# A change to a kernel

A Trainium2 kernel in raw Bass. Each change is traced through the code before it is run; then its result is given, and at the end why.

## The inputs

From the reference program:

~~~python
kernel_name = 'mk_gnn_resnorm_d4_gnn_r8_6d6cba'
~~~

The reference program's inputs, by name, type and shape:

~~~text
x: float32 [6250, 128]
src: int32 [106250]
dst: int32 [106250]
edge_attr_16: float32 [106250, 16]
edge_attr_4: float32 [106250, 4]
edge_attr_64: float32 [106250, 64]
node_vec1: float32 [6250, 1]
L0_gnn_Wl0: float32 [128, 256]
L0_gnn_bl0: float32 [256]
L0_gnn_Wr0: float32 [128, 256]
L0_gnn_g0: float32 [256]
L0_gnn_b0: float32 [256]
L0_gnn_Wl1: float32 [256, 256]
L0_gnn_bl1: float32 [256]
L0_gnn_Wr1: float32 [256, 256]
L0_gnn_g1: float32 [256]
L0_gnn_b1: float32 [256]
L0_gnn_Wp: float32 [256, 128]
L0_gnn_bp: float32 [128]
L2_gnn_W_sc0: float32 [32, 32]
L2_gnn_W_sc1: float32 [32, 32]
L2_gnn_W_l1_0: float32 [32, 32]
L2_gnn_W_l1_1: float32 [32, 32]
L2_gnn_W_fc1: float32 [64, 64]
L2_gnn_W_fc2: float32 [64, 128]
L2_gnn_W_l2_A0: float32 [32, 32]
L2_gnn_W_l2_B0: float32 [32, 32]
L2_gnn_W_l2_C1: float32 [32, 32]
L2_gnn_W_l2_D1: float32 [32, 32]
L2_gnn_W_l3_A: float32 [32, 1]
L2_gnn_W_l3_B: float32 [32, 1]
L3_gnn_W_ep: float32 [16, 16]
L3_gnn_b_ep: float32 [16]
L3_gnn_W_lin: float32 [128, 128]
L3_gnn_W_edge: float32 [16, 128]
L3_gnn_att_src: float32 [4, 32]
L3_gnn_att_dst: float32 [4, 32]
L3_gnn_att_edge: float32 [4, 32]
L3_gnn_bias: float32 [128]
L3_gnn_ln_g: float32 [128]
L3_gnn_ln_b: float32 [128]
~~~

## The kernel

This version passes the check below. Parts that the changes do not touch are left out, as marked.

~~~python
from contextlib import ExitStack
import numpy as np
import concourse.bass as bass
from concourse import mybir
F32 = mybir.dt.float32
I32 = mybir.dt.int32
BF16 = mybir.dt.bfloat16
ALU = mybir.AluOpType
ACT = mybir.ActivationFunctionType
AX_X = mybir.AxisListType.X
P = 128
N = 6250
E = 106250
D = 128
TILES = -(-N // P)
NP = TILES * P
ETILES = -(-E // P)
# ... lines 18 to 23 left out
SLOTS = 2 * U
CREDIT = 4 * U
BODIES = -(-(ETILES + TILES) // U)
STEPS = BODIES * U
EROWS = 7 * P
EP = EROWS * P
# ... lines 30 to 33 left out
EB = 1024
EBP = BODIES * EB
RUN = 32
EF = 5
G = 7
GROUPS = TILES // G
R = 4
CBODY = RUN // R
MAXB = E // R + 2
XW = 132
HW = 136
BIG = 1.0e30
# ... lines 46 to 51 stand in the diff
    def __init__(self, nc, ctx, prefix=""):
        self.nc, self.prefix, self.taken = nc, prefix, []
        ctx.callback(self.clear)
    def clear(self):
# ... lines 56 to 60 left out
class Chain:
    def __init__(self, eng, sem, base=0, took=None):
        self.eng, self.sem, self.base, self.n, self.took = eng, sem, base, 0, took
    def put(self, ins):
        ins.then_inc(self.sem, 1)
        self.n += 1
    def sync(self):
        self.eng.wait_ge(self.sem, self.base + self.n)
        if self.took is not None:
            self.eng.sem_inc(self.took, 1)
    def __call__(self, ins):
        self.put(ins)
        self.sync()
def build(nc, a, out):
    ctx = ExitStack()
    def dram(name, shape, dt=F32):
        return nc.dram_tensor(name, shape, dt).ap()
    with ctx:
        def sb(name, shape, dt=F32, where=ctx):
            return where.enter_context(nc.sbuf_tensor(name, shape, dt))
# ... lines 81 to 97 left out
        s = {
            "srcS": sb("srcS", [P, EROWS], I32),
            "dstS": sb("dstS", [P, EROWS]),
            "iota": sb("iota", [P, P]),
            "ident": sb("ident", [P, P]),
            "ones": sb("ones", [P, P]),
            "part": sb("part", [P, 1]),
            "eighth": sb("eighth", [P, 8]),
            "stepE": sb("stepE", [1, EROWS], I32),
            "stepT": sb("stepT", [1, EROWS // 4], I32),
            "rank": sb("rank_i", [P, TILES], I32),
            "sval": sb("sval", [P, TILES, 4], I32),
            "perm": sb("perm", [P, TILES], I32),
# ... lines 111 to 116 stand in the diff
        moebius(nc, a, t, s)
        equivariant(nc, a, t, s)
        gat(nc, a, t, s, out)
    return nc
def eights(eng, work):
    with eng.Fori(0, BODIES // 4) as i:
# ... lines 123 to 141 left out
    return dve.tensor_tensor(onehot[:, 4 * half:4 * half + 4], broadcast(s["iota"][:], four, 1),
                             broadcast(s["dstS"][:, bass.ds(4 * b, 4)], four, 2), ALU.is_equal)
def setup(nc, a, t, s):
    with ExitStack() as ctx:
        def sb(name, shape, dt=F32):
            return ctx.enter_context(nc.sbuf_tensor(name, shape, dt))
        sem = Semaphores(nc, ctx)
# ... lines 149 to 156 left out
        junk = sb("junk", [P, ETILES + 1])
# ... lines 158 to 208 left out
        own = sem("setup_dve")
# ... lines 210 to 228 left out
        block = ctx.enter_context(nc.Block())
        @block.sync
        def _(sp):
# ... lines 232 to 260 left out
        def _(pool):
# ... lines 262 to 280 left out
        def _(pe):
# ... lines 282 to 303 left out
        def _(dve):
# ... lines 305 to 311 left out
            do.put(dve.tensor_copy(s["iota"][:], iota_i[:]))
            do.put(dve.tensor_copy(part_f[:], part_i[:]))
            do(dve.tensor_copy(step_f[:], step_i[:]))
            do.put(dve.tensor_scalar(tri[:], s["iota"][:], part_f[:], None, ALU.is_gt))
# ... lines 316 to 340 left out
            for i in range(TILES):
                do(dve.tensor_scalar(junk[:, 0:P], drow[:, i, :], node_f[:, i:i + 1], 0.0, ALU.is_lt, ALU.add,
                                     accum_out=cnt[:, i:i + 1]))
# ... lines 344 to 350 left out
            do(dve.tensor_tensor(bnd[:], bnd_i[:], s["iota"][0:1, 0:TILES], ALU.add))
# ... lines 352 to 379 left out
            do(dve.tensor_tensor(oh[:], broadcast(s["iota"][:], [P, TILES, P], 1), broadcast(key[:], [P, TILES, P], 2), ALU.is_equal))
# ... lines 381 to 388 left out
            for b in range(-(-TILES // 4)):
                tiles = slice(4 * b, min(4 * b + 4, TILES))
# ... lines 391 to 400 left out
class LayerNorm:
    def __init__(self, ctx, nc, new_sem, name):
        sb = lambda n, shape: ctx.enter_context(nc.sbuf_tensor(f"{name}_ln_{n}", shape, F32))
        sem = lambda n: new_sem(f"ln_{n}")
        self.stats, self.mv = sb("stats", [P, G, 6]), sb("mv", [P, G, 2])
        self.var, self.std, self.junk = sb("var", [P, G]), sb("std", [P, G]), sb("junk", [P, D])
        self.own, self.var_ready, self.std_ready = sem("own"), sem("var_ready"), sem("std_ready")
        self.free, self.ready, self.took = sem("free"), sem("ready"), sem("took")
# ... lines 409 to 417 left out
    def group(self, dve, g, v, out, sumsq=False):
        per_group = 3 * G + 1 + G * sumsq
        do = Chain(dve, self.own, g * per_group)
        rows = [v[:, bass.ds(g * G + u, 1)].rearrange("p o d -> p (o d)") for u in range(G)]
# ... lines 422 to 436 left out
        if sumsq:
            for u in range(G):
                do(dve.tensor_tensor_reduce(out=self.junk[:], in0=out(g, u)[:, 0:D], in1=out(g, u)[:, 0:D],
                                            scale=1.0, scalar=0.0, op0=ALU.mult, op1=ALU.add,
                                            accum_out=out(g, u)[:, D:D + 1]))
        dve.sem_inc(self.ready, 1)
        assert do.n == per_group
def sage(nc, a, t, s):
    with ExitStack() as ctx:
        yT = ctx.enter_context(nc.sbuf_tensor("yT", [P, 2, NP], F32))
# ... lines 447 to 449 left out
def sage_layer(nc, a, t, s, yT, rcb, layer):
    W = (D, HID)[layer]
    KB = W // P
    with ExitStack() as ctx:
        def sb(name, shape, dt=F32):
            return ctx.enter_context(nc.sbuf_tensor(f"{name}{layer}", shape, dt))
        sem = Semaphores(nc, ctx, f"sage{layer}_")
        ps = ctx.enter_context(nc.psum_tensor(f"ps{layer}", [P, 8, 512], F32))
        agg = sb("agg", [P, KB, NP])
        rows = sb("rows", [P, SLOTS, 3 * W], BF16)
# ... lines 460 to 470 left out
        scale = sb("scale", [P, 2])
        shift = sb("shift", [P, 2])
        if layer == 0:
# ... lines 474 to 486 left out
            own = xT[:].unsqueeze(1)
        else:
# ... lines 489 to 493 left out
            x1 = sb("x1row", [P, G, XW])
            own = yT
            sback = sb("sback", [P, TILES, 4], I32)
            dmax = sb("dmax", [P, TILES])
# ... lines 498 to 500 left out
        took = sem("took")
        gathered = [sem(f"gathered{u}_") for u in range(SLOTS)]
# ... lines 503 to 518 left out
        stored = [sem(f"stored{u}_") for u in range(G)]
        x_in = [sem(f"x_in{u}_") for u in range(G)]
        w1d_zero = sem("w1d_zero")
        w_in = sem("w_in")
        es_in = [sem(f"es_in{b}_") for b in range(BUFS)]
        e4_ready = sem("e4_ready")
        h_psum, h_ready, w_psum, w_ready = sem("h_psum"), sem("h_ready"), sem("w_psum"), sem("w_ready")
        w_out = [sem(f"w_out{b}_") for b in range(BUFS)]
        ea_in = [sem(f"ea_in{b}_") for b in range(BUFS)]
# ... lines 528 to 530 left out
        erow_ready = sem("erow_ready")
        erow_out = [sem(f"erow_out{b}_") for b in range(BUFS)]
        wa_ready = sem("wa_ready")
        wa_own = sem("wa_own")
# ... lines 535 to 540 stand in the diff
        def _(sp):
            if layer:
                sp.sem_inc(ln.free, 1)
                sp.dma_start(sback[:], t["srt"].rearrange("(t p) f -> p t f", p=P)).then_inc(sorted_in, 16)
            sp.wait_ge(w1d_zero, 2)
            for h in range(2):
                half = slice(64 * h, 64 * h + 64)
                sp.dma_start(w1d[half, half], a["L2_gnn_W_fc1"]).then_inc(w_in, 16)
# ... lines 549 to 553 left out
            def store_w(k, h):
                sp.wait_ge(w_ready, k + 2)
                sp.sem_inc(took, 1)
                sp.wait_ge(e4_ready, k + 1)
                sp.sem_inc(took, 1)
# ... lines 559 to 620 left out
        def _(pool):
            table = t["xs"] if layer == 0 else t["ys"]
            for n in range(STEPS):
                if n % 4 == 0 and n >= SLOTS:
                    pool.wait_ge(step_done, n + 4 + CREDIT - SLOTS)
                pool.indirect_dma_start(rows[:, n % SLOTS, :], None, table,
                                        bass.IndirectOffsetOnAxis(ap=s["srcS"][:, n:n + 1], axis=0)).then_inc(gathered[n % SLOTS], 16)
            if layer == 0:
                for n in range(TILES):
                    pool.indirect_dma_start(t["srt"][:, :], bass.IndirectOffsetOnAxis(ap=s["rank"][:, n:n + 1], axis=0),
                                            s["sval"][:, n, :], None).then_inc(sorted_out, 16)
                pool.wait_ge(sorted_out, 16 * TILES)
# ... lines 633 to 638 stand in the diff
                act.wait_ge(h_psum, k + 1)
                act.activation(hT[:], ps[:, 5, 0:2 * P], ACT.Silu, scale=1.0 / 8).then_inc(h_ready, 1)
                act.wait_ge(w_psum, k + 1)
                if not isinstance(i, int) or i > 0:
                    act.wait_ge(w_out[h], 16 * i)
                act.activation(wrow[:, h, :, 0:D], ps[:, 7, :].rearrange("p (n d) -> p n d", n=WB), ACT.Copy,
                               scale=SILU_NORM / 8).then_inc(w_ready, 1)
# ... lines 646 to 655 left out
            act.activation(scale[:], scale[:], ACT.Sqrt).then_inc(std_ready, 1)
# ... lines 657 to 667 left out
        def _(pe):
# ... lines 669 to 671 left out
            def steps(k, i, h, lo, hi):
                for u in range(lo, hi):
# ... lines 674 to 679 left out
                    for f in range(KB):
                        for part in range(3):
                            at = part * W + f * P
# ... lines 683 to 686 left out
            def group(k, i, h):
# ... lines 688 to 738 left out
        def _(dve):
# ... lines 740 to 743 left out
            if layer == 0:
# ... lines 745 to 747 left out
                do(dve.tensor_reduce(wa1[:], wedge[:].rearrange("p (h c) -> p h c", h=4), AX_X, ALU.add))
# ... lines 749 to 752 left out
                dve.sem_inc(erow_ready, 1)
            if layer:
                do = Chain(dve, order_own)
# ... lines 756 to 761 stand in the diff
            dve.memset(agg[:], 0.0).then_inc(agg_zero, 1)
            dve.wait_ge(agg_zero, 1)
            dve.sem_inc(added, 4)
            def add(k, u, tile):
# ... lines 766 to 768 left out
                into = agg[:, :, bass.ds(tile * P, P)]
                dve.tensor_tensor(into, into, ps[:, u % 4, 0:W].rearrange("p (k n) -> p k n", n=P),
                                  ALU.add).then_inc(added, 1)
            def compare(b, half):
                dve.wait_ge(step_done, 4 * b + 4 + CREDIT - U)
                one_hot(dve, s, onehot, b, half).then_inc(onehot_ready, 1)
            def group(k, i, h):
                last = isinstance(k, int) and k == BODIES - 1
                later = not isinstance(i, int) or i > 0
                for u in range(U):
                    if u % 4 == 0:
                        tiles = node_tiles(dve, s, 2 * k + u // 4)
# ... lines 781 to 792 left out
                if layer == 0:
# ... lines 794 to 798 left out
                    dve.tensor_copy(erow[:, h, :, 0], ea[:, h, P:SIDE16].bitcast(I32)).then_inc(erow_ready, 1)
            compare(0, 0)
            fours(dve, group)
            do = Chain(dve, stats_own)
# ... lines 803 to 805 left out
                do.put(dve.tensor_tensor(agg[:, k], agg[:, k], rcb[:], ALU.mult))
            do.sync()
            dve.sem_inc(agg_ready, 1)
# ... lines 809 to 815 stand in the diff
                    do(dve.tensor_scalar(grow_i[:, 1], grow_i[:, 0], bits, None, ALU.logical_shift_right))
                    do(dve.tensor_copy(grow[:, 2], grow_i[:, 1]))
                    do(dve.tensor_tensor_scan(grow[:, 3], s["ones"][0:1, 0:GROUPS], grow[:, 2], 0.0, ALU.mult, ALU.add))
                    do(dve.tensor_tensor(grow[:, 4], grow[:, 3], grow[:, 2], ALU.subtract))
                    do.put(dve.tensor_copy(s["rounds"][:, 2 * n], grow[:, 2]))
                    do(dve.tensor_copy(s["rounds"][:, 2 * n + 1], grow[:, 4]))
                do = Chain(dve, stats_own, KB)
# ... lines 823 to 856 left out
class Rounds:
    def __init__(self, ctx, nc, sem, s, name, edge_table, table, width, fields):
        sb = lambda n, shape, dt=F32: ctx.enter_context(nc.sbuf_tensor(f"{name}_{n}", shape, dt))
        self.name, self.s, self.edge_table, self.table, self.fields = name, s, edge_table, table, fields
        self.at = sb("at", [P, G])
# ... lines 862 to 864 left out
        self.idx = sb("idx", [P, R, G], I32)
        self.rows = sb("rows", [P, R, G, width])
        self.pool_group, self.pool_chunk, self.pool_round = sem("pool_group"), sem("pool_chunk"), sem("pool_round")
        self.raw_in = sem("raw_in")
        self.raw_free, self.edges_ready = sem("raw_free"), sem("edges_ready")
        self.round_done, self.took = sem("round_done"), sem("took")
        self.gathered = [sem(f"gathered{r}") for r in range(R)]
    def group(self, eng, g):
        return [eng.value_load(self.s["rounds"][0:1, n, bass.ds(g, 1)], min_val=0, max_val=MAXB) for n in range(4)]
    def bodies(self, eng, limit, c, q):
        eng.reg_alu(limit, c * CBODY + CBODY, q, ALU.min)
        return c * CBODY, eng.snap(limit).with_bounds(min_val=0, max_val=MAXB)
    def gather(self, pool):
        limit = pool.alloc_register(f"{self.name}_chunk_end")
        with pool.Fori(0, GROUPS) as g:
            q, q_before, chunks, c_before = self.group(pool, g)
            do = Chain(pool, self.pool_group, g, self.took)
            do(pool.tensor_copy(self.at[:], self.s["sptr"][:, bass.ds(g * G, G)]))
            with pool.Fori(0, chunks) as c:
# ... lines 884 to 896 left out
                lo, hi = self.bodies(pool, limit, c, q)
                with pool.Fori(lo, hi) as j:
                    place = pool.snap((j - lo) * R).with_bounds(min_val=0, max_val=RUN - R)
                    for r in range(R):
                        n = (q_before + j) * R + r + 1
                        pool.wait_ge(self.round_done, n)
                        pool.sem_inc(self.took, 1)
                        if r % 2 == 0:
# ... lines 905 to 907 left out
                            pool.wait_ge(self.pool_round, (q_before + j) * (R // 2) + r // 2 + 1)
                            pool.sem_inc(self.took, 1)
                        for u in range(G):
                            pool.indirect_dma_start(
                                self.rows[:, r, u, :], None, self.table,
                                bass.IndirectOffsetOnAxis(ap=self.idx[:, r, u:u + 1], axis=0)).then_inc(self.gathered[r], 16)
    def unpack(self, dve, ci):
        dve.wait_ge(self.raw_in, (ci + 1) * (16 * G))
# ... lines 916 to 965 stand in the diff
                pool.indirect_dma_start(t["x2"][:, :], bass.IndirectOffsetOnAxis(ap=s["perm"][:, n:n + 1], axis=0),
                                        fold[:, n, :], None).then_inc(scattered, 16)
# ... lines 968 to 1098 stand in the diff
                for u in range(G):
                    n = g * G + u
                    do.put(dve.tensor_tensor_reduce(out=junk[:, u], in0=fold[:, n], in1=fold[:, n], scale=1.0, scalar=0.0,
                                                    op0=ALU.mult, op1=ALU.add, accum_out=arg[:, n:n + 1]))
                    do.put(dve.tensor_tensor_reduce(out=junk[:, G + u], in0=fold[:, n], in1=xd[:, n, 0:D], scale=1.0, scalar=0.0,
                                                    op0=ALU.mult, op1=ALU.add, accum_out=xy[:, n:n + 1]))
# ... lines 1105 to 1144 left out
def equivariant(nc, a, t, s):
    MC = 320
    with ExitStack() as ctx:
        def sb(name, shape, dt=F32):
            return ctx.enter_context(nc.sbuf_tensor(f"eq_{name}", shape, dt))
        sem = Semaphores(nc, ctx, "eq_")
# ... lines 1151 to 1165 left out
        m2 = sb("m2", [P, 3, D + 1])
# ... lines 1167 to 1173 left out
        own = sem("own")
# ... lines 1175 to 1178 left out
        gathered = [sem(f"gathered{u}") for u in range(SLOTS)]
# ... lines 1180 to 1184 left out
        block = ctx.enter_context(nc.Block())
        @block.sync
        def _(sp):
# ... lines 1188 to 1200 left out
            for d in range(3):
                at = 32 + 32 * d
# ... lines 1203 to 1206 left out
                n, at = ((1, 96), (2, 0), (2, 32))[d]
# ... lines 1208 to 1216 left out
            with sp.Fori(0, QUADS // 4) as i:
                for r in range(4):
                    q = 4 * i + r
                    tiles = node_tiles(sp, s, q)
# ... lines 1221 to 1235 left out
        def _(pool):
            pool.wait_ge(f_all, 1)
            for n in range(STEPS):
                q = n // 4
                if n % 4 == 0 and q >= 4:
                    pool.wait_ge(msg_ready, q - 3 + 2)
                pool.indirect_dma_start(frow[:, n % SLOTS, :], None, t["f"],
                                        bass.IndirectOffsetOnAxis(ap=s["srcS"][:, n:n + 1], axis=0)).then_inc(gathered[n % SLOTS], 16)
        @block.scalar
        def _(act):
            act.sem_inc(pb_ready, 4)
            with act.Fori(0, QUADS // 4) as i:
                for r in range(4):
                    act.wait_ge(msg_ready, 4 * i + r + 1)
                    for u in range(4):
                        slot = 4 * r + u
                        act.wait_ge(w_row_in[slot], 16 * i + 16)
                        for f in range(4):
                            lo = 0 if f == 0 else 64
# ... lines 1255 to 1262 left out
        def _(pe):
# ... lines 1264 to 1315 left out
            do(dve.tensor_scalar(rowscale[:], s["part"][:], 32.0, 1.0 / 3.0 ** 0.5 - 1.0, ALU.is_ge, ALU.mult))
# ... lines 1317 to 1362 left out
            def turn(i, r, ahead):
                q = 4 * i + r
                nxt, nr = q + 2, (r + 2) % 4
                tiles = node_tiles(dve, s, q)
                for u in range(4):
                    add(q, r, u, tiles[u])
                    if ahead and u < 3:
                        message(u, nxt, i + (r + 2) // 4, nr)
                if ahead:
                    one_hots(nxt, nr)
# ... lines 1373 to 1428 left out
def gat(nc, a, t, s, out):
    NEG = 0.2
    heads, cols = 4, D // 4
    with ExitStack() as ctx:
        def sb(name, shape, dt=F32):
            return ctx.enter_context(nc.sbuf_tensor(f"gt_{name}", shape, dt))
        sem = Semaphores(nc, ctx, "gt_")
# ... lines 1436 to 1444 left out
        rd = Rounds(ctx, nc, sem, s, "gt", t["edge"], t["h"], HW, EF)
# ... lines 1446 to 1453 left out
        den = sb("den", [P, G, heads])
        acc = sb("acc", [P, G, D])
        prod = sb("prod", [P, 2, G, D])
        valid = sb("valid", [P, 2, G])
        limit_ = sb("limit", [P, 2, G])
        dg = sb("dg", [P, G])
        rdeg = sb("rdeg", [P, G])
        kk = sb("kk", [P, 2])
        x_in, w_in, own = sem("x_in"), sem("w_in"), sem("own")
        xt_psum, xt_ready, h_psum, h_ready = sem("xt_psum"), sem("xt_ready"), sem("h_psum"), sem("h_ready")
        w_ready, h_out, nodes_in = sem("w_ready"), sem("h_out"), sem("nodes_in")
        grp, bod, end = sem("group_own"), sem("body_own"), sem("end_own")
        below_ready, ex_ready = sem("below_ready"), sem("ex_ready")
        scattered = sem("scattered")
        block = ctx.enter_context(nc.Block())
        H_OUT = 16 * (2 * GROUPS + 1)
        @block.sync
        def _(sp):
            sp.dma_start(x3[:], t["x3"].rearrange("(t p) d -> p t d", p=P)).then_inc(x_in, 16)
            sp.dma_start(wc[:, 0:D], a["L3_gnn_W_lin"]).then_inc(w_in, 16)
            for n, name in enumerate(("att_src", "att_dst")):
                sp.dma_start(att[:, n], a["L3_gnn_" + name].rearrange("h c -> (h c)").partition_broadcast(P)).then_inc(w_in, 16)
            for tile, name in ((bias, "bias"), (gain, "ln_g"), (shift, "ln_b")):
                sp.dma_start(tile[:], a["L3_gnn_" + name].partition_broadcast(P)).then_inc(w_in, 16)
            by_group = t["h"].rearrange("(g u p) f -> g p u f", p=P, u=G)
            own_by_group = t["hx"].rearrange("(g u p) f -> g p u f", p=P, u=G)
            sp.wait_ge(x_in, 16)
            sp.dma_start(t["hx"].rearrange("(t p) f -> p t f", p=P)[:, :, HW:HW + D], x3[:]).then_inc(h_out, 16)
            for g in range(GROUPS):
                sp.wait_ge(h_ready, G * (g + 1))
                rows = hrow[:, g * G:(g + 1) * G]
                sp.dma_start(by_group[g], rows).then_inc(h_out, 16)
                sp.dma_start(own_by_group[g][:, :, 0:HW], rows).then_inc(h_out, 16)
        @block.gpsimd
        def _(pool):
            pool.wait_ge(h_out, H_OUT)
            for n in range(TILES):
                pool.indirect_dma_start(own_row[:, n, :], None, t["hx"],
                                        bass.IndirectOffsetOnAxis(ap=s["perm"][:, n:n + 1], axis=0)).then_inc(nodes_in, 16)
            rd.gather(pool)
            for n in range(TILES):
                real = min(P, N - n * P)
                if n % G == 0:
                    pool.wait_ge(ln[1].ready, n // G + 1)
                pool.indirect_dma_start(out[:, :], bass.IndirectOffsetOnAxis(ap=s["perm"][0:real, n:n + 1], axis=0),
                                        res[0:real, n, :], None).then_inc(scattered, 16)
            pool.wait_ge(scattered, 16 * TILES)
        @block.scalar
        def _(act):
            with act.Fori(0, GROUPS) as g:
                q, q_before, chunks, c_before = rd.group(act, g)
                with act.Fori(0, q) as j:
                    for half in range(2):
                        act.wait_ge(below_ready, (q_before + j) * 2 + g + half + 1)
                        act.activation(ex[:], below[:], ACT.Exp).then_inc(ex_ready, 1)
                act.wait_ge(below_ready, (q_before + q) * 2 + g + 1)
                act.activation(ex[:], below[:], ACT.Exp).then_inc(ex_ready, 1)
            with act.Fori(0, GROUPS) as g:
                for k in range(2):
                    ln[k].scalar_group(act, g)
        @block.tensor
        def _(pe):
            pe.wait_ge(x_in, 16)
            def project(n):
                pe.wait_ge(xt_ready, n + 1)
                if n >= 2:
                    pe.wait_ge(h_ready, n - 1)
                pe.matmul(ps[:, 2 + n % 2, 0:HW], xt[:, n % 2], wc[:], start=True, stop=True).then_inc(h_psum, 1)
            for n in range(TILES):
                if n >= 2:
                    pe.wait_ge(xt_ready, n - 1)
                pe.transpose(ps[:, n % 2, 0:P], x3[:, n], s["ident"][:]).then_inc(xt_psum, 1)
                if n == 1:
                    pe.wait_ge(w_ready, 1)
                if n:
                    project(n - 1)
            project(TILES - 1)
# ... lines 1531 to 1565 left out
                do.put(dve.tensor_copy(dg[:], s["sdeg"][:, mine]))
# ... lines 1567 to 1667 left out
    src = pad(v["src"], (EP + EB,))
# ... lines 1669 to 1697 left out
~~~

## The check

Each version is built for the chip and then run in the instruction-level simulator with its race detector on. The run must end, and the outputs must be finite and agree with the reference within bounds. A version can fail by a data race, a semaphore race, a deadlock, NaN or inf, wrong values, a read of memory that it has not written, or a refusal by the build. The simulator fills memory that was never written with NaN and refuses most reads of bytes that still belong to an earlier tile.

## Change 1, to the kernel above

~~~diff
--- before.py
+++ after.py
@@ -46,6 +46,11 @@
 WB = U // 2
 WTILES = 2 * BODIES * WB
 QUADS = STEPS // 4
+SPAN = 48
+SIZES = (2, 7, 8, 10, 9, 13)
+NG = len(SIZES)
+UPTO = tuple(sum(SIZES[:g + 1]) for g in range(NG))
+PART = tuple(slice(UPTO[g] - SIZES[g], UPTO[g]) for g in range(NG))
 WW = D + 4
 SILU_NORM = 1.679
 class Semaphores:
@@ -111,6 +116,17 @@
             "sdeg": sb("sdeg", [P, TILES]),
             "sptr": sb("sptr", [P, TILES]),
             "rounds": sb("rounds", [1, 4, GROUPS], I32),
+            "eptr": sb("eptr", [P, TILES]),
+            "base": sb("base", [P, 1]),
+            "span_deg": sb("span_deg", [P, TILES]),
+            "span_at": sb("span_at", [P, TILES], I32),
+            "span_src": sb("span_src", [P, TILES, SPAN + 2 * NG + 2], I32),
+            "tile_max": sb("tile_max", [1, TILES]),
+            "turns": sb("turns", [1, 8], I32),
+            "spans": sb("spans", [1, 1], I32),
+            "plan": sb("plan", [P, TILES]),
+            "plan_q": sb("plan_q", [1, 4, 8]),
+            "plan_i": sb("plan_i", [1, 2, 8], I32),
         }
         setup(nc, a, t, s)
         sage(nc, a, t, s)
@@ -535,6 +551,7 @@
         sorted_out, sorted_in, order_own = sem("sorted_out"), sem("sorted_in"), sem("order_own")
         deg_ready, dmax_ready = sem("deg_ready"), sem("dmax_ready")
         edge_w_in = sem("edge_w_in")
+        plan_ready, span_in = sem("plan_ready"), sem("span_in")
         block = ctx.enter_context(nc.Block())
         n_in = 16 * 7
         @block.sync
@@ -633,6 +650,10 @@
             else:
                 pool.wait_ge(deg_ready, 1)
                 pool.partition_all_reduce(dmax[:], s["sdeg"][:], P, bass.bass_isa.ReduceOp.max).then_inc(dmax_ready, 1)
+                pool.wait_ge(plan_ready, 1)
+                for n in range(TILES):
+                    span_sources(pool, a, s, n).then_inc(span_in, 16)
+                pool.wait_ge(span_in, 16 * TILES)
         @block.scalar
         def _(act):
             def prepare(k, i, h):
@@ -756,6 +777,9 @@
                 dve.wait_ge(sorted_in, 16)
                 do.put(dve.tensor_copy(s["perm"][:], sback[:, :, 0]))
                 do.put(dve.tensor_scalar(s["sptr"][:], sback[:, :, 1], float(EF), None, ALU.mult))
+                do.put(dve.tensor_copy(s["eptr"][:], sback[:, :, 1]))
+                do.put(dve.memset(s["base"][:], 0.0))
+                do.put(dve.memset(s["span_src"][:], 0))
                 do(dve.tensor_copy(s["sdeg"][:], sback[:, :, 2]))
                 dve.sem_inc(deg_ready, 1)
                 order_n = do.n
@@ -809,7 +833,11 @@
             if layer:
                 do = Chain(dve, order_own, order_n)
                 dve.wait_ge(dmax_ready, 1)
+                do.put(dve.tensor_copy(s["tile_max"][:], dmax[0:1, :]))
                 do(dve.tensor_reduce(grow[:, 0], dmax[0:1, :].rearrange("o (g t) -> o g t", t=G), AX_X, ALU.max))
+                count_spans(dve, do, s)
+                plan_span(dve, do, s)
+                dve.sem_inc(plan_ready, 1)
                 for n, (extra, bits) in enumerate(((R - 1, 2), (R * CBODY - 1, 5))):
                     do(dve.tensor_scalar(grow[:, 1], grow[:, 0], float(extra), None, ALU.add))
                     do(dve.tensor_copy(grow_i[:, 0], grow[:, 1]))
@@ -916,50 +944,125 @@
         dve.tensor_copy(self.edges[:], self.raw[:, :, :, 0:self.fields]).then_inc(self.edges_ready, 1)
         dve.wait_ge(self.edges_ready, ci + 1)
         dve.sem_inc(self.raw_free, 1)
+def count_spans(dve, do, s):
+    q = s["plan_q"]
+    magic = 1.5 * 2.0 ** 23
+    do(dve.tensor_reduce(q[:, 0, 0:1], s["tile_max"][:], AX_X, ALU.max))
+    do(dve.tensor_scalar(q[:, 0, 0:1], q[:, 0, 0:1], float(SPAN - 1), 1.0 / SPAN, ALU.add, ALU.mult))
+    do(dve.tensor_scalar(q[:, 0, 0:1], q[:, 0, 0:1], 0.5 / SPAN - 0.5, magic, ALU.add, ALU.add))
+    do(dve.tensor_scalar(q[:, 0, 0:1], q[:, 0, 0:1], -magic, 1.0, ALU.add, ALU.max))
+    do(dve.tensor_copy(s["spans"][:], q[:, 0, 0:1]))
+def plan_span(dve, do, s):
+    q, qi, base = s["plan_q"], s["plan_i"], s["base"]
+    do(dve.tensor_scalar(s["span_deg"][:], s["sdeg"][:], base[:], 0.0, ALU.subtract, ALU.max))
+    do.put(dve.tensor_scalar(s["span_deg"][:], s["span_deg"][:], float(SPAN), None, ALU.min))
+    do(dve.tensor_scalar(s["plan"][:], s["eptr"][:], base[:], float(EBP - SPAN), ALU.add, ALU.min))
+    do.put(dve.tensor_copy(s["span_at"][:], s["plan"][:]))
+    for g in range(NG):
+        do.put(dve.tensor_reduce(q[:, 0, g:g + 1], s["tile_max"][:, PART[g]], AX_X, ALU.max))
+    do.sync()
+    do(dve.tensor_scalar(q[:, 0, 0:NG], q[:, 0, 0:NG], base[0:1], 0.0, ALU.subtract, ALU.max))
+    do(dve.tensor_scalar(q[:, 0, 0:NG], q[:, 0, 0:NG], float(SPAN), 1.0, ALU.min, ALU.add))
+    do(dve.tensor_copy(qi[:, 0, 0:NG], q[:, 0, 0:NG]))
+    do(dve.tensor_scalar(qi[:, 1, 0:NG], qi[:, 0, 0:NG], 1, None, ALU.logical_shift_right))
+    do(dve.tensor_copy(q[:, 1, 0:NG], qi[:, 1, 0:NG]))
+    do(dve.tensor_scalar(q[:, 1, 0:NG], q[:, 1, 0:NG], 1.0, None, ALU.max))
+    for g in range(NG - 2, -1, -1):
+        do(dve.scalar_tensor_tensor(q[:, 1, g:g + 1], q[:, 1, g + 1:g + 2], 1.0, q[:, 1, g:g + 1], ALU.add, ALU.max))
+    do(dve.tensor_copy(s["turns"][:, 0:NG], q[:, 1, 0:NG]))
+PLAN_OPS = 4 + NG + 6 + (NG - 1) + 1
+def span_sources(pool, a, s, n):
+    return pool.indirect_dma_start(s["span_src"][:, n, 0:SPAN], None, a["src"].rearrange("(e o) -> e o", o=1),
+                                   bass.IndirectOffsetOnAxis(ap=s["span_at"][:, n:n + 1], axis=0))
+def turn_counts(eng, s):
+    return [eng.value_load(s["turns"][0:1, g:g + 1], min_val=1, max_val=SPAN // 2 + NG - 1) for g in range(NG)]
+def span_count(eng, s):
+    return eng.value_load(s["spans"][0:1, 0:1], min_val=1, max_val=E // SPAN + 2)
 def moebius(nc, a, t, s):
     EPS = 1e-7
-    PARTS = (0, 3, 6)
+    TURN_OPS = 4 * NG + 37
     with ExitStack() as ctx:
         def sb(name, shape, dt=F32):
             return ctx.enter_context(nc.sbuf_tensor(f"mb_{name}", shape, dt))
         sem = Semaphores(nc, ctx, "mb_")
         xd = sb("xd", [P, TILES, XW])
+        rows = sb("rows", [P, 2, TILES, XW])
         fold = sb("fold", [P, TILES, D])
-        cz_all = sb("cz_all", [P, TILES])
-        rd = Rounds(ctx, nc, sem, s, "mb", t["edge"], t["x1"], XW, 1)
+        idx = sb("idx", [P, 2, TILES], I32)
         ln = LayerNorm(ctx, nc, sem, "mb")
-        xg = sb("xg", [P, G, XW])
-        u_ = sb("u", [P, G, D])
-        cz = sb("cz", [P, 2, G])
-        cz1 = sb("cz1", [P, 2, G])
-        cz2 = sb("cz2", [P, 2, G])
-        n2 = sb("n2", [P, G])
-        y2 = sb("y2", [P, G])
-        dg = sb("dg", [P, G])
-        kk = sb("kk", [P, 2])
-        junk = sb("junk", [P, 4 * G, D])
-        dots = sb("dots", [P, 2, G])
-        q_ = sb("q", [P, G])
-        w = [sb(f"w{n}", [P, 2, G]) for n in range(9)]
-        v = [sb(f"v{n}", [P, G]) for n in range(10)]
-        bm = sb("bm", [P, 2, 2, G])
-        gm = sb("gm", [P, G])
-        scaled = sb("scaled", [P, G, D])
+        cz = sb("cz", [P, 2, TILES])
+        cz1 = sb("cz1", [P, 2, TILES])
+        cz2 = sb("cz2", [P, 2, TILES])
+        n2 = sb("n2", [P, TILES])
+        widest = max(SIZES)
+        prod = sb("prod", [P, 2, 2, widest, D])
+        junk = prod[:].rearrange("p a b w d -> p (a b w) d")
+        dots = sb("dots", [P, TILES])
+        q_ = sb("q", [P, TILES])
+        w = [sb(f"w{n}", [P, TILES]) for n in range(9)]
+        v = [sb(f"v{n}", [P, TILES]) for n in range(10)]
+        bm = sb("bm", [P, 2, TILES])
+        gm = sb("gm", [P, TILES])
         z = [sb(f"z{n}", [P, TILES]) for n in range(10)]
         rdeg = sb("rdeg", [P, TILES])
         nodes_in = sem("nodes_in")
-        grp, bod, q_own = sem("group_own"), sem("body_own"), sem("q_own")
-        gm_ready, scaled_ready = sem("gm_ready"), sem("scaled_ready")
+        arrived, go, src_ready, plan_own = sem("arrived"), sem("go"), sem("src_ready"), sem("plan_own")
+        q_own = sem("q_own")
         fin = sem("final_own")
         f_ready, f_back = sem("f_ready"), sem("f_back")
         scattered = sem("scattered")
+        took = sem("took")
+        idx_ready = [sem(f"idx_ready{r}") for r in range(2)]
+        gathered = [[sem(f"gathered{r}_{g}") for g in range(NG)] for r in range(2)]
+        consumed = [[sem(f"consumed{r}_{g}") for g in range(NG)] for r in range(2)]
+        gm_ready = sem("gm_ready")
+        scaled_ready, own = sem("scaled_ready"), sem("own")
+        span_in = sem("span_in")
+        per_span = [*idx_ready, *gathered[0], *gathered[1], gm_ready, scaled_ready, own, span_in]
         block = ctx.enter_context(nc.Block())
+        def phases(turns):
+            for p in reversed(range(NG)):
+                yield p, turns[p + 1] if p + 1 < NG else 0, turns[p]
+        @block.sync
+        def _(sp):
+            for r in range(2):
+                for g in range(NG):
+                    sp.sem_inc(consumed[r][g], 1)
+            with sp.Fori(0, span_count(sp, s)) as c:
+                sp.wait_ge(arrived, 3 * c + 3)
+                sp.sem_inc(took, 1)
+                for x in (*per_span, *consumed[0], *consumed[1]):
+                    sp.sem_clear(x)
+                for r in range(2):
+                    for g in range(NG):
+                        sp.sem_inc(consumed[r][g], 1)
+                sp.sem_inc(go, 1)
         @block.gpsimd
         def _(pool):
+            pool.sem_inc(src_ready, 1)
             for n in range(TILES):
                 pool.indirect_dma_start(xd[:, n, :], None, t["x1"],
                                         bass.IndirectOffsetOnAxis(ap=s["perm"][:, n:n + 1], axis=0)).then_inc(nodes_in, 16)
-            rd.gather(pool)
+            with pool.Fori(0, span_count(pool, s)) as c:
+                for p, lo, hi in phases(turn_counts(pool, s)):
+                    with pool.Fori(lo, hi) as b:
+                        for r in range(2):
+                            pool.wait_ge(idx_ready[r], b + 1)
+                            pool.sem_inc(took, 1)
+                            for g in range(p + 1):
+                                pool.wait_ge(consumed[r][g], b + 1)
+                                pool.sem_inc(took, 1)
+                                for n in range(PART[g].start, PART[g].stop):
+                                    pool.indirect_dma_start(rows[:, r, n, :], None, t["x1"],
+                                                            bass.IndirectOffsetOnAxis(ap=idx[:, r, n:n + 1], axis=0)
+                                                            ).then_inc(gathered[r][g], 16)
+                pool.sem_inc(arrived, 1)
+                pool.wait_ge(go, c + 1)
+                pool.sem_inc(took, 1)
+                for n in range(TILES):
+                    span_sources(pool, a, s, n).then_inc(span_in, 16)
+                pool.wait_ge(span_in, 16 * TILES)
+                pool.sem_inc(src_ready, 1)
             for n in range(TILES):
                 if n % G == 0:
                     pool.wait_ge(ln.ready, n // G + 1)
@@ -968,131 +1071,131 @@
             pool.wait_ge(scattered, 16 * TILES)
         @block.scalar
         def _(act):
-            with act.Fori(0, GROUPS) as g:
-                q, q_before, chunks, c_before = rd.group(act, g)
-                with act.Fori(0, q) as j:
-                    for r in range(R):
-                        act.wait_ge(gm_ready, (q_before + j) * R + r + 1)
-                        for u in range(G):
-                            ins = act.activation(scaled[:, u], rd.rows[:, r, u, 0:D], ACT.Copy, scale=gm[:, u:u + 1])
-                            if u in PARTS:
-                                ins.then_inc(scaled_ready, 1)
+            with act.Fori(0, span_count(act, s)) as c:
+                turns = turn_counts(act, s)
+                act.wait_ge(src_ready, c + 1)
+                act.sem_inc(took, 1)
+                for r in range(2):
+                    act.copy(idx[:, r, :], s["span_src"][:, :, r]).then_inc(idx_ready[r], 1)
+                for p, lo, hi in phases(turns):
+                    with act.Fori(lo, hi) as b:
+                        for r in range(2):
+                            for g in range(p + 1):
+                                act.wait_ge(gathered[r][g], (b + 1) * (16 * SIZES[g]))
+                                act.sem_inc(took, 1)
+                            act.copy(idx[:, r, 0:UPTO[p]],
+                                     s["span_src"][:, 0:UPTO[p], bass.ds(2 * b + (2 + r), 1)].rearrange("p t o -> p (t o)")
+                                     ).then_inc(idx_ready[r], 1)
+                            act.wait_ge(gm_ready, 2 * b + (r + 1))
+                            act.sem_inc(took, 1)
+                            for n in range(UPTO[p]):
+                                act.activation(rows[:, r, n, 0:D], rows[:, r, n, 0:D], ACT.Copy,
+                                               scale=gm[:, n:n + 1]).then_inc(scaled_ready, 1)
+                            if p + 1 < NG:
+                                act.sem_inc(scaled_ready, TILES - UPTO[p])
+                act.sem_inc(arrived, 1)
+                act.wait_ge(go, c + 1)
+                act.sem_inc(took, 1)
             for n, (function, scale) in enumerate(((ACT.Sqrt, 1.0), (ACT.Ln, 1.0), (ACT.Tanh, 0.5))):
                 act.wait_ge(f_ready, n + 1)
                 act.activation(z[1][:], z[0][:], function, scale=scale).then_inc(f_back, 1)
             ln.scalar(act)
         @block.vector
         def _(dve):
-            limit = dve.alloc_register("mb_chunk_end")
+            do = Chain(dve, q_own)
+            do.put(dve.memset(fold[:], 0.0))
+            do.put(dve.memset(cz[:], 0.0))
+            do(dve.memset(n2[:], 0.0))
             dve.wait_ge(nodes_in, 16 * TILES)
-            dve.sem_inc(rd.raw_free, 1)
-            dve.sem_inc(rd.round_done, R)
-            GROUP_OPS, BODY_OPS = 10, 2 * (32 + 27 + 34)
-            pair = [P, 2, G]
-            with dve.Fori(0, GROUPS) as g:
-                q, q_before, chunks, c_before = rd.group(dve, g)
-                do = Chain(dve, grp, g * GROUP_OPS, rd.took)
-                mine = bass.ds(g * G, G)
-                do.put(dve.tensor_copy(xg[:], xd[:, mine, :]))
-                do.put(dve.tensor_copy(y2[:], xd[:, mine, D]))
-                do.put(dve.tensor_copy(dg[:], s["sdeg"][:, mine]))
-                do.put(dve.memset(u_[:], 0.0))
-                do.put(dve.memset(cz[:], 0.0))
-                do.put(dve.memset(n2[:], 0.0))
-                do.put(dve.memset(kk[:, 0:1], 0.0))
-                do(dve.memset(kk[:, 1:2], 1.0))
-                with dve.Fori(0, chunks) as c:
-                    rd.unpack(dve, c_before + c)
-                    lo, hi = rd.bodies(dve, limit, c, q)
-                    with dve.Fori(lo, hi) as j:
-                        do_b = Chain(dve, bod, (q_before + j) * BODY_OPS)
-                        do_q = Chain(dve, q_own, (q_before + j) * (2 * G))
-                        y2b = y2[:].unsqueeze(1).broadcast_to(pair)
-                        for half in range(2):
-                            rows = rd.rows[:, 2 * half:2 * half + 2]
-                            for r in range(2):
-                                dve.wait_ge(rd.gathered[2 * half + r], (q_before + j + 1) * (16 * G))
-                                for u in range(G):
-                                    do_b.put(dve.tensor_tensor_reduce(
-                                        out=junk[:, r * G + u], in0=rows[:, r, u, 0:D], in1=xg[:, u, 0:D], scale=1.0, scalar=0.0,
-                                        op0=ALU.mult, op1=ALU.add, accum_out=dots[:, r, u:u + 1]))
-                            def fold_dot(do_, r, u):
-                                do_.put(dve.tensor_tensor_reduce(
-                                    out=junk[:, (2 + r) * G + u], in0=rows[:, r, u, 0:D], in1=u_[:, u], scale=1.0, scalar=0.0,
-                                    op0=ALU.mult, op1=ALU.add, accum_out=q_[:, u:u + 1]))
-                            def do_over(ins, tiles):
-                                do_b.put(ins)
-                                for u in tiles:
-                                    fold_dot(do_q, 0, u)
-                                do_b.sync()
-                            t0, an, pr, den, rm, valid, al, nn, m2 = w
-                            xs2 = rows[:, :, :, D]
-                            do_b.put(dve.tensor_tensor(valid[:], dg[:].unsqueeze(1).broadcast_to(pair),
-                                                       kk[:].unsqueeze(2).broadcast_to(pair), ALU.is_gt))
-                            do_over(dve.tensor_tensor(pr[:], xs2, y2b, ALU.mult), (0,))
-                            do_b.put(dve.tensor_scalar(kk[:], kk[:], 2.0, None, ALU.add))
-                            do_over(dve.tensor_scalar(t0[:], dots[:], -2.0, 1.0, ALU.mult, ALU.add), (1,))
-                            do_b.put(dve.tensor_tensor(den[:], pr[:], t0[:], ALU.add))
-                            do_over(dve.tensor_tensor(an[:], t0[:], y2b, ALU.add), (2,))
-                            do_b.put(dve.tensor_scalar(rm[:], den[:], EPS, None, ALU.max))
-                            do_over(dve.scalar_tensor_tensor(nn[:], an[:], -1.0, xs2, ALU.add, ALU.add), ())
-                            do_over(dve.reciprocal(rm[:], rm[:]), (3,))
-                            do_over(dve.tensor_tensor(rm[:], rm[:], valid[:], ALU.mult), (4,))
-                            do_b.put(dve.tensor_tensor(al[:], an[:], rm[:], ALU.mult))
-                            do_b.put(dve.tensor_tensor(m2[:], nn[:], den[:], ALU.mult))
-                            do_over(dve.scalar_tensor_tensor(bm[:, :, 0], xs2, -1.0, rm[:], ALU.add, ALU.mult), (5,))
-                            do_b.put(dve.tensor_tensor(m2[:], m2[:], rm[:], ALU.mult))
-                            do_b.put(dve.tensor_tensor(t0[:], al[:], dots[:], ALU.mult))
-                            do_over(dve.tensor_tensor(an[:], bm[:, :, 0], y2b, ALU.mult), (6,))
-                            do_b.put(dve.tensor_tensor(m2[:], m2[:], rm[:], ALU.mult))
-                            do_b.put(dve.tensor_tensor(bm[:, :, 1], t0[:], an[:], ALU.add))
-                            do_b.sync()
-                            for r in range(2):
-                                n = (q_before + j) * R + 2 * half + r + 1
-                                alr, m2r = al[:, r], m2[:, r]
-                                if r == 0:
-                                    do_q.sync()
-                                else:
-                                    for u in range(G):
-                                        fold_dot(do_b, 1, u)
-                                h1, h2, xy, aa, ww, dd, rr, ap, nb, n2b = v
-                                do_b.put(dve.tensor_tensor(h1[:], cz[:, 0], dots[:, r], ALU.mult))
-                                do_b.put(dve.tensor_tensor(h2[:], cz[:, 1], bm[:, r, 0], ALU.mult))
-                                do_b(dve.tensor_tensor(ww[:], n2[:], m2r, ALU.mult))
-                                do_b(dve.tensor_tensor(h1[:], h1[:], q_[:], ALU.add))
-                                do_b(dve.tensor_tensor(h1[:], h1[:], alr, ALU.mult))
-                                do_b(dve.tensor_tensor(xy[:], h1[:], h2[:], ALU.add))
-                                do_b(dve.tensor_scalar(xy[:], xy[:], 2.0, 1.0, ALU.mult, ALU.add))
-                                do_b.put(dve.tensor_tensor(aa[:], xy[:], m2r, ALU.add))
-                                do_b(dve.tensor_tensor(dd[:], xy[:], ww[:], ALU.add))
-                                do_b(dve.tensor_scalar(rr[:], dd[:], EPS, None, ALU.max))
-                                do_b(dve.reciprocal(rr[:], rr[:]))
-                                do_b.put(dve.scalar_tensor_tensor(nb[:], n2[:], -1.0, rr[:], ALU.add, ALU.mult))
-                                do_b(dve.tensor_tensor(ap[:], aa[:], rr[:], ALU.mult))
-                                dve.scalar_tensor_tensor(gm[:], alr, -1.0, nb[:], ALU.mult, ALU.mult).then_inc(gm_ready, 1)
-                                do_b.put(dve.scalar_tensor_tensor(n2b[:], aa[:], -1.0, n2[:], ALU.add, ALU.add))
-                                do_b.put(dve.tensor_tensor(cz1[:], cz[:], ap[:].unsqueeze(1).broadcast_to(pair), ALU.mult))
-                                do_b(dve.scalar_tensor_tensor(cz2[:], bm[:, r], -1.0, nb[:].unsqueeze(1).broadcast_to(pair),
-                                                              ALU.mult, ALU.mult))
-                                do_b.put(dve.tensor_tensor(n2b[:], n2b[:], dd[:], ALU.mult))
-                                do_b(dve.tensor_tensor(cz[:], cz1[:], cz2[:], ALU.add))
-                                do_b(dve.tensor_tensor(n2b[:], n2b[:], rr[:], ALU.mult))
-                                do_b(dve.tensor_tensor(n2[:], n2b[:], rr[:], ALU.mult))
-                                for u in range(G):
-                                    if u == 0 or u - 1 in PARTS:
-                                        dve.wait_ge(scaled_ready, (n - 1) * len(PARTS) + sum(p < u for p in PARTS) + 1)
-                                    do_b.put(dve.scalar_tensor_tensor(u_[:, u], u_[:, u], ap[:, u:u + 1], scaled[:, u], ALU.mult, ALU.add))
-                                do_b.sync()
-                                dve.sem_inc(rd.round_done, 1)
-                        assert do_b.n == BODY_OPS, do_b.n
-                do.put(dve.tensor_copy(fold[:, mine], u_[:]))
-                do(dve.tensor_copy(cz_all[:, mine], cz[:, 0]))
-                assert do.n == GROUP_OPS, do.n
+            def turn(do, p, b, r):
+                T = UPTO[p]
+                n = 0
+                for g in range(p + 1):
+                    part, k = PART[g], SIZES[g]
+                    px, pu = prod[:, g % 2, 0, 0:k], prod[:, g % 2, 1, 0:k]
+                    dve.wait_ge(gathered[r][g], (b + 1) * (16 * k))
+                    do.put(dve.tensor_tensor(px, rows[:, r, part, 0:D], xd[:, part, 0:D], ALU.mult))
+                    at = do.n
+                    dve.wait_ge(consumed[1 - r][g], b + (1 + r))
+                    do.put(dve.tensor_tensor(pu, rows[:, r, part, 0:D], fold[:, part], ALU.mult))
+                    dve.wait_ge(do.sem, do.base + at)
+                    do.put(dve.tensor_reduce(dots[:, part], px, AX_X, ALU.add))
+                    dve.wait_ge(do.sem, do.base + at + 1)
+                    do.put(dve.tensor_reduce(q_[:, part], pu, AX_X, ALU.add))
+                do.sync()
+                dt, qq = dots[:, 0:T], q_[:, 0:T]
+                t0, an, pr, den, rm, valid, al, nn, m2 = (x[:, 0:T] for x in w)
+                h1, h2, xy, aa, ww, dd, rr, ap, nb, n2b = (x[:, 0:T] for x in v)
+                b0, b1, cc0, cc1, m = bm[:, 0, 0:T], bm[:, 1, 0:T], cz[:, 0, 0:T], cz[:, 1, 0:T], n2[:, 0:T]
+                xs2, y2 = rows[:, r, 0:T, D], xd[:, 0:T, D]
+                do.put(dve.tensor_scalar(valid, s["span_deg"][:, 0:T], s["iota"][:, bass.ds(2 * b + r, 1)], None, ALU.is_gt))
+                do.put(dve.tensor_scalar(t0, dt, -2.0, 1.0, ALU.mult, ALU.add))
+                do.put(dve.tensor_tensor(pr, xs2, y2, ALU.mult))
+                do(dve.tensor_tensor(h1, cc0, dt, ALU.mult))
+                do.put(dve.tensor_tensor(den, pr, t0, ALU.add))
+                do.put(dve.tensor_tensor(an, t0, y2, ALU.add))
+                do(dve.tensor_tensor(h1, h1, qq, ALU.add))
+                do.put(dve.tensor_scalar(rm, den, EPS, None, ALU.max))
+                do(dve.scalar_tensor_tensor(nn, an, -1.0, xs2, ALU.add, ALU.add))
+                do.put(dve.reciprocal(rm, rm))
+                do(dve.tensor_tensor(m2, nn, den, ALU.mult))
+                do(dve.tensor_tensor(rm, rm, valid, ALU.mult))
+                do.put(dve.tensor_tensor(al, an, rm, ALU.mult))
+                do.put(dve.scalar_tensor_tensor(b0, xs2, -1.0, rm, ALU.add, ALU.mult))
+                do(dve.tensor_tensor(m2, m2, rm, ALU.mult))
+                do.put(dve.tensor_tensor(h1, h1, al, ALU.mult))
+                do.put(dve.tensor_tensor(h2, cc1, b0, ALU.mult))
+                do(dve.tensor_tensor(m2, m2, rm, ALU.mult))
+                do.put(dve.tensor_tensor(xy, h1, h2, ALU.add))
+                do(dve.tensor_tensor(ww, m, m2, ALU.mult))
+                do(dve.tensor_scalar(xy, xy, 2.0, 1.0, ALU.mult, ALU.add))
+                do.put(dve.tensor_tensor(aa, xy, m2, ALU.add))
+                do(dve.tensor_tensor(dd, xy, ww, ALU.add))
+                do.put(dve.tensor_tensor(t0, al, dt, ALU.mult))
+                do(dve.tensor_scalar(rr, dd, EPS, None, ALU.max))
+                do.put(dve.tensor_tensor(an, b0, y2, ALU.mult))
+                do(dve.reciprocal(rr, rr))
+                do.put(dve.scalar_tensor_tensor(nb, m, -1.0, rr, ALU.add, ALU.mult))
+                do(dve.tensor_tensor(ap, aa, rr, ALU.mult))
+                dve.scalar_tensor_tensor(gm[:, 0:T], al, -1.0, nb, ALU.mult, ALU.mult).then_inc(gm_ready, 1)
+                do.put(dve.tensor_tensor(b1, t0, an, ALU.add))
+                do.put(dve.scalar_tensor_tensor(n2b, aa, -1.0, m, ALU.add, ALU.add))
+                do.put(dve.tensor_tensor(cz1[:, :, 0:T], cz[:, :, 0:T], ap.unsqueeze(1).broadcast_to([P, 2, T]), ALU.mult))
+                do.sync()
+                do.put(dve.scalar_tensor_tensor(cz2[:, :, 0:T], bm[:, :, 0:T], -1.0, nb.unsqueeze(1).broadcast_to([P, 2, T]),
+                                                ALU.mult, ALU.mult))
+                do(dve.tensor_tensor(n2b, n2b, dd, ALU.mult))
+                do.put(dve.tensor_tensor(cz[:, :, 0:T], cz1[:, :, 0:T], cz2[:, :, 0:T], ALU.add))
+                do(dve.tensor_tensor(n2b, n2b, rr, ALU.mult))
+                do(dve.tensor_tensor(m, n2b, rr, ALU.mult))
+                for g in range(p + 1):
+                    for n in range(PART[g].start, PART[g].stop):
+                        if n % 2 == 0 or n == PART[g].start:
+                            dve.wait_ge(scaled_ready, b * (2 * TILES) + (r * TILES + min(n + 2 - n % 2, T)))
+                        ins = dve.scalar_tensor_tensor(fold[:, n], fold[:, n], ap[:, n:n + 1], rows[:, r, n, 0:D], ALU.mult, ALU.add)
+                    ins.then_inc(consumed[r][g], 1)
+            with dve.Fori(0, span_count(dve, s)) as c:
+                for p, lo, hi in phases(turn_counts(dve, s)):
+                    with dve.Fori(lo, hi) as b:
+                        do = Chain(dve, own, b * (2 * TURN_OPS))
+                        for r in range(2):
+                            turn(do, p, b, r)
+                            assert do.n == (r + 1) * TURN_OPS - 4 * (NG - 1 - p), do.n
+                            if p + 1 < NG:
+                                dve.sem_inc(own, 4 * (NG - 1 - p))
+                            do.n = (r + 1) * TURN_OPS
+                do = Chain(dve, plan_own, c * (PLAN_OPS + 1))
+                do(dve.tensor_scalar(s["base"][:], s["base"][:], float(SPAN), None, ALU.add))
+                plan_span(dve, do, s)
+                assert do.n == PLAN_OPS + 1, do.n
+                dve.sem_inc(arrived, 1)
+                dve.wait_ge(go, c + 1)
+                dve.sem_inc(took, 1)
             do = Chain(dve, fin)
             arg, back, nrm, nc_, rn, ff, aa, dd, xy, yy = z
             x2s = xd[:, :, D]
             for n in range(TILES):
-                do.put(dve.scalar_tensor_tensor(fold[:, n], xd[:, n, 0:D], cz_all[:, n:n + 1], fold[:, n], ALU.mult, ALU.add))
+                do.put(dve.scalar_tensor_tensor(fold[:, n], xd[:, n, 0:D], cz[:, 0, n:n + 1], fold[:, n], ALU.mult, ALU.add))
             do(dve.tensor_scalar(rdeg[:], s["sdeg"][:], 1.0, None, ALU.max))
             do.put(dve.reciprocal(rdeg[:], rdeg[:]))
             for g in range(GROUPS):
~~~

### Trace

1. Hunks in order.
   - Constants: `SPAN = 48`, `SIZES`, `NG`, `UPTO`, `PART`.
   - New persistent SBUF tensors: `eptr`, `base`, `span_*`, `tile_max`, `turns`, `spans`, `plan*`.
   - Layer 1 of sage: semaphores `plan_ready`, `span_in`; a pool tail that gathers `span_src`; copies and memsets on the `order_own` chain; `count_spans` and `plan_span`.
   - New helpers.
   - `moebius`: buffers `rows`, `idx`, `prod`; semaphores `gathered`, `consumed`, `idx_ready`, `gm_ready`, `scaled_ready`, `own`, `arrived`, `go`, `src_ready`; SP clears semaphores per span; new pool, ACT and DVE loops; `cz_all` becomes `cz[:, 0]`.

2. Shapes. TILES = ceil(6250/128) = 49. `SIZES` sums to 49, NG = 6, and `UPTO` is (2, 9, 17, 27, 36, 49). Large SBUF items per partition: `rows` 2·49·132·4 = 51744, `xd` 25872, `fold` 25088, `prod` 2·2·13·128·4 = 26624, `span_src` 49·62·4 = 12152. These come to about 141 KB. The remaining printed `moebius` and `s` tensors are a few KB each, against about 208 KiB usable. `junk` views `prod` as 52 rows; the printed uses reach row 13.

3. Do the counts match the asserts? `plan_span` has 4 + 6 + 6 + 5 + 1 = 22 operations, which is `PLAN_OPS`; with the `base` add it is 23, as asserted. A turn has 4 per part plus 37 in the list from `valid` to the last `m`, with `gm` outside the chain. That equals `TURN_OPS` at p = 5; a smaller p lacks 4·(5 − p), which `dve.sem_inc(own, ...)` supplies after the synced `do(... m ...)`. All earlier `own` increments have landed by then.

4. Loop bounds. `turns[5]` is at least 1, and each lower g is at least one greater through `(q[g+1] + 1) max q[g]`. So phases never overlap or run backwards. The largest `turns[0]` is 24 + 5 = 29, the declared maximum. With b = 28, r = 1 the next index column is 2·28 + 3 = 59, below 62. Columns 48 to 61 hold the zero memset, so they gather row 0. `iota` reaches column 57, and `is_gt` on `span_deg` masks beyond the degree.

5. Do masked edges spoil the fold? With `valid` 0, `rm`, `al`, `b0` and `m2` are 0. Then `xy`, `aa`, `dd` and `rr` are 1, `ap` is 1 and `gm` is 0. `fold`, `cz` and `n2` stay unchanged and finite.

6. Span count: (max+47)/48 + 0.5/48 − 0.5, rounded by the magic constant, gives the ceiling. A maximum of 48 gives 95/48 − 0.49, which rounds to 1; 49 gives 2 − 0.49, which rounds to 2. The extra prefetch after the last span uses `span_at` clamped to `EBP - SPAN`, so it still lies in `src`, whose length `EP + EB` is larger. The indirect read with 48 elements from an (e, 1) view has the form of a run read; the original gather lines that could confirm it are left out.

7. First contents. In sage the memsets and copies are closed by `do(dve.tensor_copy(s["sdeg"]...))`. `tile_max` is put before a synced reduce. `plan_ready` follows the synced `turns` copy. The pool waits for it, gathers, and waits for `16 * TILES`. `turns`, `spans` and `span_src` are therefore written before `moebius`.

8. Index flow. ACT copies columns 0 and 1, so `idx_ready[r]` = 1. Pool at b = 0 needs 1. ACT waits for `gathered[r][g]` at 16·SIZES[g], meaning the DMAs have finished with `idx[r]`, then overwrites it and makes `idx_ready[r]` 2. Pool at b = 1 needs 2. At a phase change the copy covers `UPTO[p]`, more than the next phase uses. This closes.

9. Row reuse. SP sets every `consumed` to 1. Pool at b needs b + 1, and DVE adds one per turn on the last write of each part. For r = 0, DVE waits `consumed[1] >= b + 1`, the end of turn (b − 1, 1); for r = 1, `consumed[0] >= b + 2`, the end of (b, 0). Part g is active for contiguous b from 0, so counts do not slip. ACT scales rows in place only after `gm_ready`, which follows the synced dot reductions; `xs2` is column D, which ACT leaves alone.

10. `prod` alternates on g % 2. At g = 1 the wait for own + 5 covers all four operations of g = 0, before g = 2 rewrites that half. `px` and `pu` are each waited for before their reduce. The later arithmetic also waits: `rm` by the sync on `nn`, `cz2` after `do.sync()`, and the final `cz` after the sync on `n2b`.

11. Can `act.sem_inc(scaled_ready, TILES - UPTO[p])` release DVE early? At p = 0 ACT issues two activations, each adding 1, then adds 47. DVE waits for base + 2. The Trainium skill, on PSUM, distinguishes sequencer-only semaphore operations from engine completions, and says a trailing increment may fire while engine work is in flight. If this increment is such an instruction, base + 2 can be met by the 47, and DVE could read unscaled rows. Other such increments in the code follow a wait on the engine's own chain, while this one does not. Whether the builder makes this increment wait its turn behind the activations is not shown. This is the only place where a suspicion stays partly open. If increments on ACT take effect in queue order, the counts are exact: T by activations, then padding to 49, so the next turn's base is r·49 or b·98.

12. Scaled counts otherwise. At n = 9, the start of part 2, the wait is for 10, covering tile 9; odd tiles inside a part are covered by their even neighbour; the last is capped at T. At b = 3, r = 1, T = 49, n = 48: 3·98 + 49 + 49 = 392, reached by the last activation of that turn.

13. Clears. SP waits for `arrived >= 3c + 3`, one each from pool, ACT and DVE, none of which can arrive again before `go`. DVE arrives after synced plan operations that follow its `consumed` increments, and after waiting for the last scaled tile. ACT's last `idx_ready` copies precede those activations on its queue. Gathers have been waited for by ACT and DVE. `span_in` is filled only after `go`, and awaited by the pool before its next arrival. `consumed` is set to 1 before `go`. For c = 1, `src_ready` needs 2: the initial 1 plus the pool's one after refilling. No cycle appears: pool's refill depends only on `go`.

14. Plan data against readers. `span_at`, `turns` and `base` are rewritten by DVE after the last turn. By then pool and ACT have loaded the old `turns`, since their loads precede the work DVE consumed, and the old `span_at` gathers were awaited. The new `turns` are loaded after `go`.

15. Operand legality. GpSimd touches only SBUF and DRAM. The dynamic `iota` column is a [P, 1] fp32 scalar, which VectorE reads per partition; whether it may carry a register offset the Trainium skill does not say. Indices stay below 2^24, so the ACT copy of int32 is exact.

16. Weighing. Counts, bounds, masks, reuse and clears all close. The riskiest new access is DVE's read of scaled `rows`; it closes by `dve.wait_ge(scaled_ready, ...)` if the padding stays behind the activations on ACT's queue. Should it run ahead, the fault would be a semaphore race, met first on the first shortened phase. The forecast is a pass, with that reservation.

Verdict before the run: it passes the check (chance of passing: 66 in 100).

### Result

The version failed with a semaphore race.

~~~text
SemaphoreRace: Activation (I-16090) increments semaphore 144:mb_scaled_ready from 722 to 735 and is not ordered after DVE (I-17351)'s wait for it >= 688, which can be met by Activation (I-16054) (incremented it to 687), Activation (I-16055) (incremented it to 688) and also by this update: on hardware the wait may pass after either.
~~~

## Trying a fix

Step 11 found this fault, at another phase: 722 to 735 is the padding 49 − 36 at p = 4, b = 7, r = 0, and 688 is 7·98 + 2. The padding must follow the activations' own increments, so ACT has to wait for the last one.

~~~diff
--- before.py
+++ after.py
@@ -1093,4 +1093,5 @@
                                                scale=gm[:, n:n + 1]).then_inc(scaled_ready, 1)
                             if p + 1 < NG:
+                                act.wait_ge(scaled_ready, b * (2 * TILES) + (r * TILES + UPTO[p]))
                                 act.sem_inc(scaled_ready, TILES - UPTO[p])
                 act.sem_inc(arrived, 1)
~~~

The new wait asks for 686 + 36 = 722 in the failing turn, so the padding comes after every increment that a DVE wait of that turn counts. It cannot deadlock, because all of those activations are already issued. Counts, space and clears stay as they were. The `own` padding on DVE already follows a sync over that chain. What remains is a later fault at a phase or span boundary that the first run never reached. Chance of passing: 77 in 100.

The patched version deadlocked.

~~~text
DeadlockException: Deadlock detected!
simulate(): machine quiescent with 5 timeline(s) still parked — deadlock:
  The program has branches, so an instruction said to be still to come may never run.
  Core 0: PL is stuck at I-15526 (DMACopy, kernel.py:975): it waits for descriptor-ring space: Sem121 is 0 and must be >= 1280.
  Core 0: SP is stuck at I-19644 (EventSemaphore): barrier_Pool_Activation_PE_DVE_SP_release (Sem97) is 0 and must be >= 1. PL I-19647 (EventSemaphore, just before kernel.py:61) would add 4, but comes 163 instructions after I-15526, where PL is stuck; 5 more instructions would add to it.
  Core 0: PE is stuck at I-19640 (EventSemaphore): barrier_Pool_Activation_PE_DVE_SP_release (Sem97) is 0 and must be >= 1. PL I-19647 (EventSemaphore, just before kernel.py:61) would add 4, but comes 163 instructions after I-15526, where PL is stuck; 5 more instructions would add to it.
[cut]
~~~

### A second try, on top of the first

The first fault is gone, and one that it hid now shows. The cut message has Pool stuck in `span_sources` after SP's clears, waiting for ring space until Sem121 reaches 1280; it is 0. Counting back from 144, `mb_scaled_ready`, in allocation order makes 121 likely `gathered[0][2]`. With `SIZES[2]` = 8 it gains 128 a turn, so 1280 is ten turns. `*gathered[0], *gathered[1]` in `per_span` lets SP zero completion counts that Pool's ring still waits for, although the DMAs are done. `span_in` has the same slip in every later span. A repair can let these counts only grow. ACT and DVE then need the turns of earlier spans per part, because the parts differ; a small tile summed beside the plan supplies them.

~~~diff
--- before.py
+++ after.py
@@ -124,4 +124,5 @@
             "tile_max": sb("tile_max", [1, TILES]),
             "turns": sb("turns", [1, 8], I32),
+            "before": sb("before", [1, 8], I32),
             "spans": sb("spans", [1, 1], I32),
             "plan": sb("plan", [P, TILES]),
@@ -781,4 +782,5 @@
                 do.put(dve.memset(s["base"][:], 0.0))
                 do.put(dve.memset(s["span_src"][:], 0))
+                do.put(dve.memset(s["before"][:], 0))
                 do(dve.tensor_copy(s["sdeg"][:], sback[:, :, 2]))
                 dve.sem_inc(deg_ready, 1)
@@ -977,4 +979,6 @@
 def turn_counts(eng, s):
     return [eng.value_load(s["turns"][0:1, g:g + 1], min_val=1, max_val=SPAN // 2 + NG - 1) for g in range(NG)]
+def turns_before(eng, s):
+    return [eng.value_load(s["before"][0:1, g:g + 1], min_val=0, max_val=(E // SPAN + 2) * (SPAN // 2 + NG - 1)) for g in range(NG)]
 def span_count(eng, s):
     return eng.value_load(s["spans"][0:1, 0:1], min_val=1, max_val=E // SPAN + 2)
@@ -1019,5 +1023,5 @@
         scaled_ready, own = sem("scaled_ready"), sem("own")
         span_in = sem("span_in")
-        per_span = [*idx_ready, *gathered[0], *gathered[1], gm_ready, scaled_ready, own, span_in]
+        per_span = [*idx_ready, gm_ready, scaled_ready, own]
         block = ctx.enter_context(nc.Block())
         def phases(turns):
@@ -1062,5 +1066,5 @@
                 for n in range(TILES):
                     span_sources(pool, a, s, n).then_inc(span_in, 16)
-                pool.wait_ge(span_in, 16 * TILES)
+                pool.wait_ge(span_in, (c + 1) * (16 * TILES))
                 pool.sem_inc(src_ready, 1)
             for n in range(TILES):
@@ -1074,4 +1078,5 @@
             with act.Fori(0, span_count(act, s)) as c:
                 turns = turn_counts(act, s)
+                before = turns_before(act, s)
                 act.wait_ge(src_ready, c + 1)
                 act.sem_inc(took, 1)
@@ -1082,5 +1087,5 @@
                         for r in range(2):
                             for g in range(p + 1):
-                                act.wait_ge(gathered[r][g], (b + 1) * (16 * SIZES[g]))
+                                act.wait_ge(gathered[r][g], (before[g] + b + 1) * (16 * SIZES[g]))
                                 act.sem_inc(took, 1)
                             act.copy(idx[:, r, 0:UPTO[p]],
@@ -1109,5 +1114,5 @@
             do(dve.memset(n2[:], 0.0))
             dve.wait_ge(nodes_in, 16 * TILES)
-            def turn(do, p, b, r):
+            def turn(do, p, b, r, before):
                 T = UPTO[p]
                 n = 0
@@ -1115,5 +1120,5 @@
                     part, k = PART[g], SIZES[g]
                     px, pu = prod[:, g % 2, 0, 0:k], prod[:, g % 2, 1, 0:k]
-                    dve.wait_ge(gathered[r][g], (b + 1) * (16 * k))
+                    dve.wait_ge(gathered[r][g], (before[g] + b + 1) * (16 * k))
                     do.put(dve.tensor_tensor(px, rows[:, r, part, 0:D], xd[:, part, 0:D], ALU.mult))
                     at = do.n
@@ -1177,17 +1182,19 @@
                     ins.then_inc(consumed[r][g], 1)
             with dve.Fori(0, span_count(dve, s)) as c:
+                before = turns_before(dve, s)
                 for p, lo, hi in phases(turn_counts(dve, s)):
                     with dve.Fori(lo, hi) as b:
                         do = Chain(dve, own, b * (2 * TURN_OPS))
                         for r in range(2):
-                            turn(do, p, b, r)
+                            turn(do, p, b, r, before)
                             assert do.n == (r + 1) * TURN_OPS - 4 * (NG - 1 - p), do.n
                             if p + 1 < NG:
                                 dve.sem_inc(own, 4 * (NG - 1 - p))
                             do.n = (r + 1) * TURN_OPS
-                do = Chain(dve, plan_own, c * (PLAN_OPS + 1))
+                do = Chain(dve, plan_own, c * (PLAN_OPS + 2))
+                do.put(dve.tensor_tensor(s["before"][:, 0:NG], s["before"][:, 0:NG], s["turns"][:, 0:NG], ALU.add))
                 do(dve.tensor_scalar(s["base"][:], s["base"][:], float(SPAN), None, ALU.add))
                 plan_span(dve, do, s)
-                assert do.n == PLAN_OPS + 1, do.n
+                assert do.n == PLAN_OPS + 2, do.n
                 dve.sem_inc(arrived, 1)
                 dve.wait_ge(go, c + 1)
~~~

No completion count of a Pool DMA now falls inside the block, so the ring's wait for 1280 stays met. `before` is zeroed ahead of `plan_ready`, then added to before `plan_span` rewrites `turns`; its readers load it on the same side of `go` as `turns`. The plan chain grows to 24 operations a span. The new tile takes 32 bytes. The main risk is six more loaded registers on ACT and on DVE, with further faults past the span end next. Chance of passing: 66 in 100.

The patched version passed the check.

The patched version passes and was not run on a chip. Both patches cure their faults. Step 11's padding did not require ACT's wait: DVE could have padded after its own waits. That wait gives up ACT's early move to the next turn. Naming Sem121 `gathered[0][2]` rests on left-out allocation lines. The `span_in` hunk was not tested alone.

## Why change 1 failed

The first fault is decided by the race detector's rule: an increment that a wait did not count is safe when ordered after the wait, or after the increments that it counted. Queue order behind activations gives neither, because a bare `sem_inc` is sequencer work. Before the change each `scaled_ready` increment rode on an activation, and there was no padding.

The second fault has its own rule: the completion count of a Pool DMA may not be lowered while the descriptor ring can still wait for its old value. The deadlock message shows such a wait, for 1280 on a count that is 0; that the clear lowered this count rests on the name given to Sem121, and the second patch, which takes the gather and `span_in` counts out of the clears, bears it out. Finished data and satisfied engine waits do not make the clear safe. Before the change, the printed lines of this block cleared no semaphore inside it; the gathers counted on through `q_before`.

A chip can be harmed by the padding. The Trainium skill, on PSUM, says that the sequencer waits only for prior instructions to be dispatched. At p = 0 both activations can be in flight when 47 is added, so DVE may fold unscaled `rows` (not run). What the clear does on a chip was not run either.

The trace in hindsight. Step 11 found the line, cited the right rule, and then set it aside: "If increments on ACT take effect in queue order, the counts are exact". That assumed an order which the cited rule denies to sequencer operations. Step 16 repeated the condition and forecast a pass, although it named the failure and its first phase correctly.

Step 11 is also wrong that only this increment lacks a wait on its engine's own work: `act.sem_inc(arrived, 1)` lacks one too. Step 13 covered it through DVE's wait for the last scaled tile, but early padding breaks that cover. In the patched version that wait can be met only by the last activation's increment.

Step 13 missed the second fault. "Gathers have been waited for by ACT and DVE" is true, but it left out another reader of those counts, Pool's descriptor ring. So step 16's "Counts, bounds, masks, reuse and clears all close" does not hold. The printed code shows the clear, while the ring's wait appears only in the deadlock message. The counts in steps 3 and 12 recount correctly.

To carry over. When a change pads a semaphore with a bare `sem_inc` after engine instructions that count on it, check that the padding is ordered after their completion or after the consumer's wait. When it clears a semaphore that DMAs increment, look for every reader of the old count, the descriptor ring included, and not only for the waits written in the kernel.
